# A change to a kernel

A Trainium2 kernel in raw Bass. Each change is traced through the code before it is run; then its result is given, and at the end why.

## The inputs

From the reference program:

~~~python
kernel_name = 'mk_flamingo_gated_d2_seqx_r8_944c7f'
~~~

The reference program's inputs, by name, type and shape:

~~~text
x: float32 [4, 256, 256]
ctx_2048: float32 [4, 256, 256]
mask_BxS2_ik0: int32 [4, 256]
g_xattn: float32 [2]
g_ffn: float32 [2]
L0_xattn_Wq: float32 [256, 256]
L0_xattn_bq: float32 [256]
L0_xattn_Wk: float32 [256, 256]
L0_xattn_bk: float32 [256]
L0_xattn_Wv: float32 [256, 256]
L0_xattn_bv: float32 [256]
L0_xattn_Wo: float32 [256, 256]
L0_xattn_bo: float32 [256]
L0_xattn_ln_gamma: float32 [256]
L0_xattn_ln_beta: float32 [256]
L0_xattn_residual_scale: float32 []
L0_ffn_W1: float32 [7, 256, 256]
L0_ffn_Wg: float32 [7, 256, 256]
L0_ffn_W2: float32 [7, 256, 256]
L0_ffn_Ws1: float32 [256, 256]
L0_ffn_Wsg: float32 [256, 256]
L0_ffn_Ws2: float32 [256, 256]
L0_ffn_gate_w: float32 [256, 7]
L0_ffn_gate_b: float32 [7]
L0_ffn_biases: float32 [7]
L1_xattn_Wi: float32 [768, 16]
L1_xattn_bi: float32 [16]
L1_xattn_Wf: float32 [768, 16]
L1_xattn_bf: float32 [16]
L1_xattn_ln_scale: float32 [256]
L1_ffn_w_gate: float32 [1024, 256]
L1_ffn_w_up: float32 [1024, 256]
L1_ffn_w_down: float32 [256, 1024]
~~~

## The kernel

This version passes the check below. Parts that the changes do not touch are left out, as marked.

~~~python
from contextlib import ExitStack
import numpy as np
import concourse.bass as bass
from concourse import mybir
P = 128
F32, F32R, BF16, U32, I32, F8 = (mybir.dt.float32, mybir.dt.float32r, mybir.dt.bfloat16, mybir.dt.uint32, mybir.dt.int32,
                                 mybir.dt.float8e4)
ALU = mybir.AluOpType
ACT = mybir.ActivationFunctionType
AX = mybir.AxisListType
K_TERM = (0, 0, 0, 1, 1, 1, 2, 2)
Q_TERM = (0, 1, 2, 0, 1, 2, 0, 1)
# ... lines 13 to 19 left out
    def add(self, instruction):
        instruction.then_inc(self.sem, 1)
        self.n += 1
        return self.n
    def wait(self, n=None):
        self.engine.wait_ge(self.sem, self.n if n is None else n)
# ... lines 26 to 28 left out
PROJECT_BANK = (4, 5, 6, 7, 4, 6, 7, 5)
# ... lines 30 to 41 left out
WARM = ((0, 14), (5, 46), (7, 42), (7, 8), (6, 12), (7, 6), (6, 4), (6, 4), (6, 10), (6, 6), (5, 5), (4, 7))
# ... lines 43 to 53 left out
def moved(steps, item, behind):
    rest = [x for x in steps if x != item]
    at = rest.index(behind) + 1
# ... lines 57 to 59 left out
def step_order(NX):
    st = lambda name, *ix: [(name, i) for i in (ix or (0,))]
    plan = st("key_masks") + st("ln_in", 0) + st("ln_root", 0) + st("turn", 0, 1, 2) + st("bias_turn") + st("project", 0) + st("turn", 3)
# ... lines 63 to 80 left out
    plan += st("ln_out", 1) + flat(attention(1)) + st("v_project", 1) + st("tanh")
    plan += weave(attention(2), st("turn", 8, 9)) + weave(attention(3), st("turn", 10, 11))
    end = attention_end(3)
    residual = lambda d: [st("delta_in", d) + st("delta_root", d), st("delta_mid", d) + st("delta_out", d)]
    plan += st("warm", 11) + end[0] + end[1] + st("v_project", 2) + end[2] + st("v_project", 3) + end[3] + end[4] + flat(residual(0)) + st("project", 4) + end[5]
    plan += st("project", 5, 6, 7) + flat(residual(1)) + st("score", 16, 17) + st("warm", 6) + st("ln_in", 2)
    plan += st("score", 18, 19) + st("warm", 7) + st("ln_root", 2) + st("score", 20, 21) + st("warm", 8) + st("ln_out", 2)
    plan += st("xt", 0) + st("clamp", 16, 17, 18, 19) + st("score", 22, 23) + st("route", 0)
    rest = [st("values", 4) + st("clamp", 20, 21) + st("values_copy", 4) + st("route_rank", 0), st("clamp", 22, 23) + st("route_weigh", 0)]
    def expert(k, mx=None):
        now = st("gate", 2 * k) + st("up", 2 * k)
        if k + 1 in SPLIT_STEPS:
            now += st("w_split", k + 1)
        if k:
            now += st("out", 2 * k - 2)
        if mx is not None and mx < 12:
            now += st("mx_quantise", mx)
        now += st("gate", 2 * k + 1)
        if mx is not None and mx < 12:
            now += st("mx_grids", mx)
        now += st("up", 2 * k + 1)
        if mx is not None and mx > 0:
            now += st("mx_turn", mx - 1)
        if k:
            now += st("accumulate", 2 * k - 2) + st("out", 2 * k - 1)
        return now + (st("accumulate", 2 * k - 1) if k else [])
    plan += weave(flat([expert(k) for k in range(3)]), rest + attention(6, 4) + attention(7, 4) + attention_end(7))
    plan += st("centre")
    chain = flat(residual(2)) + st("ln_in", 3) + st("ln_root", 3) + st("ln_out", 3)
    plan += moved(weave(expert(3, 0) + expert(4, 1) + expert(5, 2), chain), ("delta_out", 2), ("accumulate", 7))
    plan += weave(expert(6, 3), st("xt", 1) + st("route", 1)) + st("x_split", 1) + weave(expert(7, 4), st("route_rank", 1) + st("route_weigh", 1))
    def cells(g, first=0):
        units = []
        for j in range(4):
            w = 4 * g + j
            u = st("cell_score", w)
            if w % 16 == 0:
                u = st("cell_exponent", w) + u
            if w % 16 < 15:
                u = u + st("cell_exponent", w + 1)
            if g > first:
                if j == 1:
                    u = st("cell_values", g - 1) + u + st("cell_values_copy", g - 1)
                if j == 3:
                    u = st("turn3", g - 1) + u + st("cell_normalise", g - 1)
            if g % 4 == 0:
                u = [[], st("turn_gates", g // 4), st("spread", g // 4), st("state", g // 2)][j] + u
            if g % 4 == 1 and j == 2:
                u = st("state", g // 2 + 1) + u
            units.append(u)
        return units
    def cells_end(g):
        return [st("cell_values", g) + st("cell_values_copy", g), st("turn3", g) + st("cell_normalise", g)]
    def prepare(n):
        return st("ln_in", 4 + n) + st("ln_root", 4 + n) + st("ln_out", 4 + n) + st("xt", 2 + n) + st("q_high", 2 * n, 2 * n + 1) \
            + st("gate_rows", n) + st("gate_soft", n) + st("q_split", 2 * n) + st("gate_scan", n) + st("q_split", 2 * n + 1) + st("gate_split", n) \
            + st("gate_decay", n) + st("gate_place", n)
    def finish(n):
# ... lines 139 to 147 stand in the diff
    line = [(1, 0), (2, 1), (3, 2), (4, None), (5, 3), (6, 4), (7, 5), (8, 6), (9, 7)]
    def stage_d(j):
        def now(name, back, per_tile=False):
            item = line[j - back] if 0 <= j - back < len(line) else None
            if item is None or (per_tile and item[1] is None):
# ... lines 153 to 155 left out
        part = lambda hf: [] if tile is None else st("gate_up", 2 * tile + hf) + st("product", 2 * tile + hf)
        turn_early = j >= 2 and j - 2 < len(line) and line[j - 2] is not None and line[j - 2][1] is None
        early, late = (now("q_turn", 2), []) if turn_early else ([], now("q_turn", 2))
        return [now("last", 4, True) + early, part(0), part(1) + late, now("quantise", 0) + now("down", 3, True)]
    ready = prepare(1)
    plan += st("q_turn", 0) + ready[:3] + flat(stage_d(0)[:3]) + ready[3:] + flat(stage_d(0)[3:])
    plan += flat(stage_d(1)) + st("warm", 1) + flat(stage_d(2)[:3])
    plan += weave(flat([cells(g, 4) for g in range(4, 8)]), [[]] + stage_d(2)[3:]) + flat(cells_end(7))
    plan += weave(finish(1), stage_d(3)[:3]) + flat(stage_d(3)[3:])
    for j in range(4, len(line) + 4):
        plan += {5: st("warm", 2), 7: st("warm", 3), 9: st("warm", 4), 10: st("warm", 5)}.get(j, []) + flat(stage_d(j))
    return plan
def flamingo_layers(nc, a, out):
    B, S, D = a["x"].shape
    NT = B * S // P
    KC = D // P
    H = 16
    HD = D // H
    HC = H // KC
    NE = a["L0_ffn_W1"].shape[0]
    TOP = 3
    NI = a["L1_ffn_w_gate"].shape[0]
    HALF = 512
    NH = B * S // HALF
# ... lines 180 to 182 left out
    with ExitStack() as ctx_:
        place = {}
        def sb(name, shape, dt=F32):
            place[name] = -(-nc.sbuf_base // 32) * 32
            return ctx_.enter_context(nc.sbuf_tensor(name, shape, dt))
# ... lines 188 to 203 left out
        krep = sb("krep", [P, 2, HC, HALF], BF16)
        qrep = sb("qrep", [P, 2, HC, HALF], BF16)
# ... lines 206 to 226 left out
        identf = sb("identf", [P, P])
        identb = sb("identb", [P, P], BF16)
        tri = sb("tri", [P, P], BF16)
        sel = sb("sel", [96, 2, H], BF16)
        dexp = sb("dexp", [P, 2, 512])
        state_sb = lambda b: probs[:, b % 2, 0:4, S:S + P]
        qstate = probs[:, :, 4:6, S:S + P]
# ... lines 234 to 255 left out
        st = sb("st", [P, NT, 6])
# ... lines 257 to 264 left out
        cmp_ = sb("cmp_", [P, 2, TH, NE, NE])
        cw = sb("cw", [P, NT, NE + 1])
        gtmp = sb("gtmp", [P, 6, S])
        npart = pvs[:, :, :].rearrange("p a t -> p (a t)").bitcast(BF16)[:, 0:6 * S].rearrange("p (q t) -> p q t", q=3)
        kdecay = cmp_[:, :, :, :, :].rearrange("p a t e f -> p (a t e f)")[:, 0:D]
# ... lines 270 to 276 stand in the diff
        xqT = wexpf[:, 0:1024].bitcast(BF16).rearrange("p (c t) -> p c t", c=KC)
        inter = wexpf[:, 1024:3072].rearrange("p (r t) -> p r t", r=2)
        sil2 = wexpf[:, 3072:4096].rearrange("p (r t) -> p r t", r=2)
        q8 = parts[:, 0, 0:2, :].rearrange("p a t -> p (a t)").bitcast(F8).rearrange("p (r t) -> p r t", r=2)
        itT = wT[:, 0:2, :, :].rearrange("p w c d -> p (w c d)").bitcast(BF16).rearrange("p (r k t) -> p r k t", r=2, k=8)
# ... lines 282 to 290 left out
        dexp_slot = lambda w: dexp[:, w % 2, :] if w < 16 or w % 4 < 2 else silu_sb[:, w % 2, :]
        probs_r = sb_rounded("probs_r", [P, 2, HC, 2 * S], "probs")
# ... lines 293 to 297 left out
        bank = ctx_.enter_context(nc.psum_tensor("bank", [P, 8, 512], F32))
        part_dram = nc.dram_tensor("part_dram", (2, 4, 3, P, HALF), BF16, kind="Internal").ap()
        names = """ctx_loaded0 ctx_loaded1 x_loaded0 x_loaded1 qkb_loaded mask_loaded bv_loaded small_loaded late_loaded router_loaded gate_loaded
            idf_made idb_made vones_made consts_made gscaled tanh_done x_beta
            mask_copied later_made small_turned bias_placed mask_placed
            turned evacuated projected kmask_made key_rows0 key_rows1 query_rows0 query_rows1 v_projected v_placed
            normed xt_turned xt_evacuated ck_stored cq_stored
            scores_done exp_done clamp_done pv_done pv_copied t1_done ctx_normed t2_done t2_copied
            wo_done wo_biased
# ... lines 307 to 313 stand in the diff
        names += [f"w_loaded{i}" for i in range(4)] + [f"mx_loaded{i}" for i in range(2)]
        names += [f"{n}_loaded{i}" for n in ("wg", "w2") for i in range(WR)]
        names += [f"{n}_stacked{u}" for n in "kq" for u in range(4)]
        s = {n: sem(n) for n in names}
        block = ctx_.enter_context(nc.Block())
# ... lines 319 to 321 left out
        def stack_load(eng, dst, slot, which, unit, terms, signal):
            for g in range(8):
                src = part_dram[which, unit, terms[g]].rearrange("(j r) t -> r j t", r=16)
# ... lines 325 to 334 left out
        def group(g):
            return g // 4, g // 2 % 2, 2 * (g // 4) + g % 2, (g % 2) * S
# ... lines 337 to 346 left out
        plan = step_order(NE + 1)
        ln_order = [i for name, i in plan if name == "ln_out"]
        project_order = [i for name, i in plan if name == "project"]
# ... lines 350 to 354 left out
        def _(sp):
# ... lines 356 to 384 left out
            def up(w):
# ... lines 386 to 394 left out
            def mx_quantise(i):
# ... lines 396 to 398 left out
            def q_split(u):
                sp.wait_ge(s[f"q_split{u % 2}"], u // 2 + 1)
# ... lines 401 to 426 left out
        def _(gp):
# ... lines 428 to 433 left out
            gp.tensor_copy(identb[:, :], identf[:, :]).then_inc(s["idb_made"], 1)
# ... lines 435 to 442 left out
            def mx_quantise(i):
# ... lines 444 to 505 left out
            for u in range(4):
                n, c = u // 2, u % 2
                src, rest = ctxT[:, c, HALF * n:HALF * n + HALF], mt1
# ... lines 509 to 514 left out
                gp.tensor_tensor(parts[:, u, 2, :], rest, parts[:, u, 1, :], ALU.subtract).then_inc(s["kl1"], 1)
                gp.wait_ge(s["kl1"], u + 1)
                gp.dma_start(part_dram[1, u].rearrange("a p t -> p a t"), parts[:, u, :, :]).then_inc(s["ck_stored"], 16)
            def x_split(_):
                gp.wait_ge(s["x_high_ready"], 1)
                gp.wait_ge(s["ck_stored"], 16 * 4)
                gp.tensor_tensor(x_low[:, :, :], xnT[:, :, HALF:2 * HALF], x_high.bitcast(F32),
                                 ALU.subtract).then_inc(s["x_low_ready"], 1)
# ... lines 523 to 544 left out
            for i in range(NT):
                gp.tensor_tensor(vaug[:, i, 0:H * VS].rearrange("p (h v) -> p h v", v=VS)[:, :, 0:HD],
                                 ctx[:, i, :].rearrange("p (h v) -> p h v", v=HD), mean_of(i), ALU.subtract).then_inc(s["ctx_v_placed"], 1)
            def w_split(k):
# ... lines 549 to 551 left out
                gp.tensor_tensor(low, raw, w_high[k % 2].bitcast(F32), ALU.subtract).then_inc(s["w_low_ready"], 1)
            def q_split(u):
# ... lines 554 to 561 left out
                gp.tensor_tensor(parts[:, u, 2, :], mt1, parts[:, u, 1, :], ALU.subtract).then_inc(s["q_split1"], 1)
            def state(b):
                n = b // 2
                gp.wait_ge(s["ge_copied"], n + 1)
                if b >= 1:
                    gp.wait_ge(s["state_done"], b)
# ... lines 568 to 572 left out
                gp.tensor_tensor(heads, heads, decay.unsqueeze(2).broadcast_to([P, H, HD]), ALU.mult).then_inc(s["keys_ready"], 1)
# ... lines 574 to 578 left out
        def _(pe):
            read_by = {}
            def claim(b, reader, count):
                if b in read_by:
                    pe.wait_ge(*read_by[b])
                read_by[b] = (s[reader], count)
# ... lines 585 to 589 left out
            def warm(i):
                bk, products = WARM[i]
                pe.wait_ge(*read_by[bk])
# ... lines 593 to 595 left out
            def bias_turn(_):
                pe.wait_ge(s["qkb_loaded"], 32)
                claim(7, "bias_placed", 3)
                pe.transpose(bank[:, 7, 0:2 * KC], bias_rows, identf[0:2 * KC, 0:2 * KC]).then_inc(s["small_turned"], 1)
            def mask_turn(_):
                pe.wait_ge(s["mask_copied"], 1)
                claim(7, "mask_placed", 1)
                pe.transpose(bank[:, 7, 0:NT], mask_f, identf[0:NT, 0:NT]).then_inc(s["small_turned"], 1)
# ... lines 604 to 624 left out
            def project(u):
# ... lines 626 to 628 left out
                bk = PROJECT_BANK[u]
# ... lines 630 to 643 left out
            def score(u):
                g, jj = u // 4, u % 4
                n, c, b, col = group(g)
                bk = score_bank(u)
# ... lines 648 to 658 left out
            def values(g):
                n, c, b, _ = group(g)
# ... lines 661 to 682 left out
            def turn2(g):
                n, c, b, _ = group(g)
# ... lines 685 to 689 left out
            def wo(w):
                bk = 4 + w % 2
# ... lines 692 to 718 left out
            def half_hidden(w, bk, reader, count, done):
                k, m = w // 2, w % 2
                n = k // (NE + 1)
                claim(bk, reader, count)
                for kk in range(KC):
                    weight = wexp[:, k % WR, bk, kk, P * m:P * m + P]
                    if k not in SPLIT_STEPS:
                        terms = [(weight, xnT[:, kk, HALF * n:HALF * n + HALF])]
                    else:
                        high = w_high[k % 2][:, 4 * bk + 2 * kk + m, :]
                        low = wexp_r[:, k % WR, bk, kk, P * m:P * m + P]
                        terms = [(high, x_high[:, kk, :]), (high, x_low[:, kk, :]), (low, x_high[:, kk, :])]
                    for q, (lhs, rhs) in enumerate(terms):
                        mm = pe.matmul(bank[:, bk, :], lhs, rhs, start=(kk == 0 and q == 0),
                                       stop=(kk == KC - 1 and q == len(terms) - 1))
                mm.then_inc(s[done], 1)
            def gate(w):
# ... lines 736 to 743 left out
            def up(w):
                half_hidden(w, 1, "h_ready", w + 1, "b_done")
            def out(o):
# ... lines 747 to 749 left out
                claim(2 + pair, "x2_acc", 2 * (o + 1))
# ... lines 751 to 756 left out
            def mx_turn(i):
                pe.wait_ge(s["mx_quant"], i + 1)
                pe.wait_ge(s["idb_made"], 1)
                claim(7, "mx_evac", i + 1)
# ... lines 761 to 763 left out
            def gate_rows(n):
                pe.wait_ge(s["xt_evacuated"], 4 + 2 * n + 2)
                pe.wait_ge(s["consts_made"], 1)
                claim(6, "gate_z", n + 1)
                for kind in range(2):
                    for kk in range(4):
                        for b in (2 * n, 2 * n + 1):
                            src = (xnT if kk < 2 else ctxT)[:, kk % 2, S * b:S * b + S]
# ... lines 772 to 777 stand in the diff
                claim(7, "ge_copied", n + 1)
                r = slice(64 * n, 64 * n + 64)
                for q, (row, ch) in enumerate(((5, 0), (5, 1), (4, 0))):
                    m = pe.transpose(bank[:, 7, 64 * q:64 * q + 64], gtmp[r, row, P * ch:P * ch + P], identf[r, r])
                m.then_inc(s["ge_turned"], 1)
            def spread(n):
                pe.wait_ge(s["decay_out"], 2 * (n + 1))
                claim(6, "qstate_ready", n + 1)
                claim(7, "qstate_ready", n + 1)
                for c in range(KC):
                    for b in (2 * n, 2 * n + 1):
                        m = pe.matmul(bank[:, 6 + b % 2, P * c:P * c + P], head_rows[32 * b:32 * b + 32, c, :], gtmp[32 * b:32 * b + 32, 4, P:2 * P],
                                      start=True, stop=True)
                m.then_inc(s["decay_spread"], 1)
            def state(b):
                pe.wait_ge(s["keys_ready"], b + 1)
                claim(7, "state_ready", b + 1)
                w = HC * VS
# ... lines 796 to 798 left out
                m.then_inc(s["state_done"], 1)
            def cell_exponent(w):
                g, j = w // 4, 2 * (w % 4)
                n, c, b, _ = group(g)
                bk = cell_bank(w)[0]
                claim(bk, "d_done", w + 1)
                pe.wait_ge(s["mb_ready"], 3 * 2 * (n + 1))
                pe.matmul(bank[:, bk, :].rearrange("p (a t) -> p a t", a=4), identb[:, :], tri[:, :].unsqueeze(1).broadcast_to([P, 4, P]),
# ... lines 807 to 817 stand in the diff
                g, j = w // 4, 2 * (w % 4)
                n, c, b, col = group(g)
                bk = cell_bank(w)[1]
                claim(bk, "c_done", w + 1)
                pe.wait_ge(s[f"k_stacked{g // 2}"], 128)
                pe.wait_ge(s[f"q_stacked{g // 2}"], 128)
                slot = (g // 2) % 2
                for q in range(2):
                    for a in range(2):
                        at = slice(col + P * a, col + P * a + P)
                        m = pe.matmul(bank[:, bk, S * q + P * a:S * q + P * a + P], krep[:, slot, j + q, at], qrep[:, slot, j + q, at],
                                      start=True, stop=True)
                m.then_inc(s["qk_done"], 1)
            def cell_values(g):
                n, c, b, _ = group(g)
                pe.wait_ge(s["c_done"], 4 * (g + 1))
                pe.wait_ge(s["qstate_ready"], n + 1)
                pe.wait_ge(s["state_ready"], b + 1)
                if g == 0:
                    pe.wait_ge(s["ctx_v_placed"], NT)
                claim(6, "pvc_copied", g + 1)
                for half in range(2):
                    for kc in range(2):
                        at = S * half + P * kc
                        if kc == 1:
                            pe.matmul(bank[:, 6, at:at + P], state_sb(b)[:, 2 * c + half, :], qstate[:, c, b % 2, :],
                                      start=True, stop=False, skip_group_check=True)
                        for q in range(4):
                            j = 4 * half + q
                            h0 = (HC * c + j) * VS
                            m = pe.matmul(bank[32 * q:32 * q + 32, 6, at:at + P], vaug[:, 2 * b + kc, h0:h0 + 32],
                                          probs[:, g % 2, j, P * kc:P * kc + P], start=(kc == 0), stop=True, skip_group_check=True)
                m.then_inc(s["pvc_done"], 1)
            def turn3(g):
                pe.wait_ge(s["pvc_copied"], g + 1)
                claim(7, "h_squared", g + 1)
                turn_heads(pvs[:, g % 2, :], s["t3_done"])
            def q_turn(k):
# ... lines 856 to 860 left out
                if n is not None:
                    bk, reader, count = 6, "xqt_copied", n + 1
                else:
                    bk, reader, count = 6 + q_tile(k) % 2, "it_copied", q_tile(k) + 1
                claim(bk, reader, count)
                for q in range(8):
                    place = 4 * (q % 2) + q // 2 if n is not None else q
                    m = pe.transpose(bank[:, bk, 64 * place:64 * place + 64].bitcast(BF16),
                                     q_out[:, k % 2, P * q:P * q + P], identb[:, :])
                m.then_inc(s["q_turned"], 1)
            def gate_up(y):
                i, hf = y // 2, y % 2
                pe.wait_ge(s["xqt_copied"], i // TH + 1)
                for r, wt, reader in ((0, wgT, "sil_done"), (1, wuT, "inter_ready")):
                    claim(2 * (y % 2) + r, reader, y + 1)
# ... lines 876 to 879 left out
            def down(i):
                pe.wait_ge(s["it_copied"], i + 1)
                claim(4 + i % 2, "x_final", i + 1)
                for k in range(8):
                    m = pe.matmul(bank[:, 4 + i % 2, 0:D], itT[:, i % 2, k, :], wdT[:, k, :], start=(k == 0), stop=(k == 7))
                m.then_inc(s["dn_done"], 1)
# ... lines 886 to 892 stand in the diff
                    steps[name](i)
        @block.scalar
        def _(act):
            seq = Count(act, s["a_seq"])
            for n in range(2):
                act.dma_start(x[:, 4 * n:4 * n + 4, :], x_dram[:, 4 * n:4 * n + 4, :]).then_inc(s[f"x_loaded{n}"], 16)
                load_weight(act, 1 + 2 * n)
            def turn(f):
                act.wait_ge(s["turned"], f + 1)
                kind, *at = TURNS[f]
                if kind == "w":
                    dst = wT[:, at[0], :, :].rearrange("p c d -> p (c d)")
                else:
                    n, c = at
                    dst = (ctxT if kind == "ctx" else xnT)[:, c, HALF * n:HALF * n + HALF]
                act.activation(dst, bank[:, TURN_BANK[f], :], ACT.Copy).then_inc(s["evacuated"], 1)
            def bias_turn(_):
                act.wait_ge(s["small_turned"], 1)
                act.wait_ge(s["kmask_made"], 2)
                for parity in range(2):
                    act.activation(bkm[:, parity, :], bank[:, 7, 0:KC], ACT.Copy, scale=kmask[:, parity:parity + 1]).then_inc(s["bias_placed"], 1)
                act.activation(bqk[:, :, :].rearrange("p j c -> p (j c)"), bank[:, 7, 0:2 * KC], ACT.Copy).then_inc(s["bias_placed"], 1)
            def project(u):
# ... lines 916 to 921 left out
                if u % 2 == 1:
                    act.activation(qrows[:, c, HALF * n:HALF * n + HALF], bank[:, PROJECT_BANK[u], :], ACT.Identity,
                                   bias=bqk[:, 1, c:c + 1]).then_inc(s["query_rows1"], 1)
                    return
                for parity in range(2):
                    act.activation(krows[:, parity, c, HALF * n:HALF * n + HALF], bank[:, PROJECT_BANK[u], :], ACT.Identity,
                                   bias=bkm[:, parity, c:c + 1], scale=kmask[:, parity:parity + 1]).then_inc(s[f"key_rows{c}"], 1)
            def tanh(_):
                act.wait_ge(s["small_loaded"], 16 * 3)
                act.activation(tg[:, :], gates[:, :], ACT.Tanh).then_inc(s["tanh_done"], 1)
            def score(u):
                g, jj = u // 4, u % 4
                bk = score_bank(u)
# ... lines 935 to 939 left out
                act.activation(score_probs(u), bank[:, bk:bk + 2, :], ACT.Exp,
                               scale=1.0 / float(np.sqrt(HD))).then_inc(s["exp_done"], 1)
            def w_split(k):
# ... lines 943 to 948 left out
                act.activation(w_high[k % 2], raw, ACT.Copy).then_inc(s["w_high_ready"], 1)
            def x_split(n):
                act.wait_ge(s["xt_turned"], 2 * n + 2)
                act.wait_ge(s["xt_evacuated"], 2 * n + 2)
                act.activation(x_high, xnT[:, :, HALF * n:HALF * n + HALF], ACT.Copy).then_inc(s["x_high_ready"], 1)
            def values_copy(g):
# ... lines 955 to 957 left out
                act.activation(pvs[:, g % 2, :], bank[:, 6, :], ACT.Copy).then_inc(s["pv_copied"], 1)
            def cell_values_copy(g):
# ... lines 960 to 962 left out
                act.activation(pvs[:, g % 2, :], bank[:, 6, :], ACT.Copy).then_inc(s["pvc_copied"], 1)
            def turn2_copy(g):
                n, c, b, _ = group(g)
                act.wait_ge(s["t2_done"], g + 1)
                act.activation(xnT[:, c, S * b:S * b + S], bank[:, 7, 0:S], ACT.Copy).then_inc(s["t2_copied"], 1)
            def xt(u):
                for c in range(KC):
                    act.wait_ge(s["xt_turned"], 2 * u + c + 1)
                    act.activation(xnT[:, c, HALF * (u % 2):HALF * (u % 2) + HALF], bank[:, XT_BANK[u] + c, :],
                                   ACT.Copy).then_inc(s["xt_evacuated"], 1)
            def route(n):
                act.wait_ge(s["rexp_in"], n + 1)
                act.activation(lg[:, 1, :, :], lg[:, 0, :, :], ACT.Exp).then_inc(s["rexp_out"], 1)
            def gate(w):
# ... lines 977 to 980 left out
                act.activation(silu_sb[:, w % 2, :], bank[:, 0, :], ACT.Silu if direct else ACT.Tanh, scale=1.0 if direct else 0.5).then_inc(s["sigmoid_done"], 1)
            def mx_turn(i):
# ... lines 983 to 993 left out
                act.activation(dst, src, ACT.Copy).then_inc(s["mx_evac"], 1)
            def q_high(u):
# ... lines 996 to 998 left out
                act.activation(parts[:, u, 0, :], xnT[:, c, HALF * n:HALF * n + HALF], ACT.Copy).then_inc(s["qh1"], 1)
            def gate_soft(n):
                r = slice(64 * n, 64 * n + 64)
                act.wait_ge(s["gate_z"], n + 1)
                k = seq.add(act.activation(gtmp[r, 5, :], gtmp[r, 5, :], ACT.Exp, scale=-1.0))
                seq.wait(k)
                act.activation(gtmp[r, 5, :], gtmp[r, 5, :], ACT.Ln, bias=1.0).then_inc(s["gate_abs"], 1)
            def gate_decay(n):
                r = slice(64 * n, 64 * n + 64)
                act.wait_ge(s["decay_in"], n + 1)
                act.activation(gtmp[r, 4, 0:P], gtmp[r, 1, 0:P], ACT.Exp, scale=-1.0, bias=gtmp[r, 0, P - 1:P]).then_inc(s["decay_out"], 1)
# ... lines 1010 to 1015 stand in the diff
            def cell_exponent(w):
                bk = cell_bank(w)[0]
# ... lines 1018 to 1024 stand in the diff
                    act.wait_ge(s["h_summed"], g - 1)
                act.activation(mt[:, g % 2, 0:S].rearrange("p (t h v) -> p t h v", t=2, v=HD),
                               bank[:, 7, :].rearrange("p (t h v) -> p t h v", t=2, v=32)[:, :, :, 0:HD], ACT.Square).then_inc(s["h_squared"], 1)
            def q_turn(k):
                act.wait_ge(s["q_turned"], k + 1)
                n = q_half(k)
                if n is not None:
                    act.activation(xqT[:, :, HALF * n:HALF * n + HALF], bank[:, 6, :].bitcast(BF16).rearrange("p (c t) -> p c t", c=2),
                                   ACT.Copy).then_inc(s["xqt_copied"], 1)
# ... lines 1034 to 1037 left out
                act.activation(itT[:, i % 2, :, :].rearrange("p k t -> p (k t)"), bank[:, 6 + i % 2, :].bitcast(BF16),
                               ACT.Copy).then_inc(s["it_copied"], 1)
            def gate_up(y):
                act.wait_ge(s["gu_done"], y + 1)
                if y >= 2:
                    act.wait_ge(s["inter_ready"], y - 1)
                act.activation(sil2[:, y % 2, :], bank[:, 2 * (y % 2), :], ACT.Silu).then_inc(s["sil_done"], 1)
# ... lines 1045 to 1051 stand in the diff
        @block.vector
        def _(v):
            seq = Count(v, s["v_seq"])
            def inverse_root(y, w, u, g):
                seq.wait()
# ... lines 1057 to 1062 left out
                seq.add(v.scalar_tensor_tensor(g, u, ROOT_C, g, ALU.subtract, ALU.mult))
                seq.add(v.scalar_tensor_tensor(y, u, ROOT_C, y, ALU.subtract, ALU.mult))
# ... lines 1065 to 1067 left out
                seq.add(v.scalar_tensor_tensor(g, u, 10.0 / (3.0 * ROOT_K ** 2), u, ALU.subtract, ALU.mult))
# ... lines 1069 to 1087 left out
            def ln_out(k):
# ... lines 1089 to 1093 left out
                for i in range(i0, i0 + TH):
                    v.tensor_scalar(tok[:, i, :], x[:, i, :], mv[:, i, 0:1], ri[:, k, i - i0:i - i0 + 1], ALU.subtract,
# ... lines 1096 to 1141 left out
            def clamp(u):
                g, jj = u // 4, u % 4
                _, _, b, _ = group(g)
# ... lines 1145 to 1149 left out
            def normalise(g):
                n, c, b, _ = group(g)
# ... lines 1152 to 1161 left out
            def wo(w):
# ... lines 1163 to 1165 left out
                v.tensor_tensor(tok[:, 2 * w:2 * w + 2, :], bank[:, 4 + w % 2, :].rearrange("p (t d) -> p t d", t=2),
                                bo[:, :].unsqueeze(1).broadcast_to([P, 2, D]), ALU.add).then_inc(s["wo_biased"], 1)
# ... lines 1168 to 1196 left out
            def route(n):
# ... lines 1198 to 1201 left out
                v.tensor_tensor(lgt, bank[:, XT_BANK[n], 0:8 * TH].rearrange("p (t e) -> p t e", e=8)[:, :, 0:NE],
                                gb[:, :].unsqueeze(1).broadcast_to([P, TH, NE]), ALU.add).then_inc(s["logits_read"], 1)
# ... lines 1204 to 1206 left out
                v.tensor_tensor(lg[:, 0, :, :], lgt, bc(lgs[:, 0, :]), ALU.subtract).then_inc(s["rexp_in"], 1)
# ... lines 1208 to 1245 left out
            def up(w):
# ... lines 1247 to 1258 left out
            def accumulate(o):
# ... lines 1260 to 1269 left out
            blocks = lambda ap: ap.unsqueeze(2).broadcast_to([P, ap.shape[1], 32])
# ... lines 1271 to 1277 left out
            def mx_quantise(i):
# ... lines 1279 to 1288 left out
            def mx_grids(i):
# ... lines 1290 to 1296 left out
            def q_split(u):
# ... lines 1298 to 1301 left out
                seq.add(v.tensor_tensor(mt2, xnT[:, c, HALF * n:HALF * n + HALF], parts[:, u, 0, :], ALU.subtract))
# ... lines 1303 to 1305 left out
                v.tensor_tensor(parts[:, u, 2, :], mt2, parts[:, u, 1, :], ALU.subtract).then_inc(s["q_split0"], 1)
            def gate_rows(n):
                r = slice(64 * n, 64 * n + 64)
                row = lambda q: gtmp[r, q, :]
                v.wait_ge(s["gates_done"], n + 1)
                seq.add(v.tensor_scalar(row(0), bank[r, 6, S:2 * S], bif[r, 1:2], None, ALU.add))
                seq.add(v.tensor_scalar(row(1), bank[r, 6, 0:S], bif[r, 0:1], None, ALU.add))
# ... lines 1313 to 1315 left out
            def gate_scan(n):
                r = slice(64 * n, 64 * n + 64)
                row = lambda q: gtmp[r, q, :]
                v.wait_ge(s["gate_abs"], n + 1)
                seq.wait()
                seq.add(v.tensor_tensor_scan(row(3), row(4), row(5), 0.0, ALU.add, ALU.subtract))
                seq.wait()
                seq.add(v.tensor_tensor(row(1), row(3), row(1), ALU.subtract))
                seq.wait()
                seq.add(v.tensor_tensor_scan(row(0), row(1), row(1), 3.0e38, ALU.min, ALU.min))
                seq.wait()
                v.tensor_scalar(last_max[r, :], gtmp[r, 0, P - 1:P], -1.0, None, ALU.mult).then_inc(s["decay_in"], 1)
# ... lines 1328 to 1347 stand in the diff
                    v.wait_ge(s["pvc_done"], 4)
                queries = xnT[:, :, HALF * n:HALF * n + HALF].rearrange("p c (b t) -> p c b t", b=2)[:, :, :, P:S]
                v.tensor_tensor(qstate, queries, bank[:, 6:8, 0:S].rearrange("p b (c t) -> p c b t", c=KC),
                                ALU.mult).then_inc(s["qstate_ready"], 1)
            def state(b):
                v.wait_ge(s["state_done"], b + 1)
# ... lines 1354 to 1356 left out
                own = head_cols.rearrange("p (r h) -> p r h", r=4).unsqueeze(3).broadcast_to([P, 4, 4, VS])
                v.tensor_tensor(state_sb(b).rearrange("p r (h v) -> p r h v", v=32)[:, :, :, 0:VS], blocks, own, ALU.mult).then_inc(s["state_ready"], 1)
            def cell_score(w):
                g, j = w // 4, 2 * (w % 4)
                v.wait_ge(s["qk_done"], w + 1)
                v.wait_ge(s["d_done"], w + 1)
# ... lines 1363 to 1367 left out
                v.scalar_tensor_tensor(probs[:, g % 2, j:j + 2, 0:S], pair(bank[:, cell_bank(w)[1], :]), 1.0 / float(np.sqrt(HD)),
                                       pair(dexp_slot(w)), ALU.mult, ALU.mult).then_inc(s["c_done"], 1)
            def centre(_):
# ... lines 1371 to 1376 left out
            def cell_normalise(g):
                n, c, b, _ = group(g)
# ... lines 1379 to 1384 left out
                row = 32 * (b % 2) + HC * c
                r2 = lambda q: rsum[:, q, :].rearrange("p (t h) -> p t h", t=2)
                of_group = lambda q: hstat[:, q, n, :].rearrange("p (t h) -> p t h", h=H)[:, 2 * (b % 2):2 * (b % 2) + 2, HC * c:HC * c + HC]
                seq.add(v.scalar_tensor_tensor(r2(0), t[:, :, :, HD], -1.0, geT[:, n, 0:2, row:row + HC], ALU.mult, ALU.max))
                dst = tok[:, 2 * b:2 * b + 2, P * c:P * c + P].rearrange("p t (h v) -> p t h v", v=HD)
                seq.add(v.tensor_tensor(dst, t[:, :, :, 0:HD], lsc[:, P * c:P * c + P].rearrange("p (h v) -> p h v", v=HD).unsqueeze(1)
                                        .broadcast_to([P, 2, HC, HD]), ALU.mult))
# ... lines 1392 to 1398 left out
                v.tensor_reduce(of_group(0), mt[:, g % 2, 0:S].rearrange("p (t h v) -> p t h v", t=2, v=HD), AX.X, ALU.add).then_inc(s["h_summed"], 1)
            def cell_mid(n):
                squares, scale, var, root, u, g = (hstat[:, q, n, :] for q in range(6))
                v.wait_ge(s["h_summed"], 4 * (n + 1))
                seq.wait()
                seq.add(v.scalar_tensor_tensor(var, squares, 1.0 / HD, scale, ALU.mult, ALU.mult))
# ... lines 1405 to 1453 left out
            steps = dict(key_masks=key_masks, mask_turn=mask_turn, ln_in=ln_in, ln_root=ln_root, ln_out=ln_out, project=project,
                         v_project=v_project, tanh=tanh, clamp=clamp, normalise=normalise, wo=wo, delta_in=delta_in, delta_root=delta_root,
                         delta_mid=delta_mid, delta_out=delta_out, route=route, route_rank=route_rank, route_weigh=route_weigh, up=up, accumulate=accumulate, mx_quantise=mx_quantise, mx_grids=mx_grids,
                         q_split=q_split, gate_rows=gate_rows, gate_scan=gate_scan, gate_split=gate_split,
                         gate_place=gate_place, spread=spread, state=state, cell_score=cell_score,
# ... lines 1459 to 1482 left out
~~~

## The check

Each version is built for the chip and then run in the instruction-level simulator with its race detector on. The run must end, and the outputs must be finite and agree with the reference within bounds. A version can fail by a data race, a semaphore race, a deadlock, NaN or inf, wrong values, a read of memory that it has not written, or a refusal by the build. The simulator fills memory that was never written with NaN and refuses most reads of bytes that still belong to an earlier tile.

## Change 1, to the kernel above

~~~diff
--- before.py
+++ after.py
@@ -139,9 +139,9 @@
         return st("cell_mid", n) + st("cell_out", n) + st("ln_in", 6 + n) + st("ln_root", 6 + n) + st("ln_out", 6 + n)
     first = prepare(0)
     plan += expert(8, 5) + weave(expert(9, 6), first[:3] + [[]] + first[3:5])
-    plan += st("q_high", 1) + st("gate_rows", 0) + st("gate", 20) + st("gate_soft", 0) + st("q_split", 0, 1) + st("out", 18) + st("gate_scan", 0) + st("up", 20)
-    plan += st("accumulate", 18) + st("gate_decay", 0) + st("gate", 21) + st("gate_split", 0) + st("up", 21) + st("mx_turn", 6)
-    plan += st("gate_place", 0) + st("out", 19) + st("w_split", 11) + st("accumulate", 19) + st("mx_quantise", 7) + st("mx_grids", 7)
+    plan += st("q_high", 1) + st("gate_rows", 0) + st("gate", 20) + st("gate_soft", 0) + st("q_split", 0, 1) + st("out", 18) + st("up", 20) + st("gate_scan", 0)
+    plan += st("accumulate", 18) + st("gate_decay", 0) + st("w_split", 11) + st("gate", 21) + st("gate_split", 0) + st("up", 21) + st("mx_turn", 6)
+    plan += st("gate_place", 0) + st("out", 19) + st("turn_rows") + st("accumulate", 19) + st("mx_quantise", 7) + st("mx_grids", 7)
     plan += weave(expert(11, 8) + expert(12, 9) + expert(13, 10), flat([cells(g) for g in range(4)]) + cells_end(3))
     plan += weave(expert(14, 11) + expert(15, 12), finish(0))
     plan += st("out", 30, 31) + st("warm", 0) + st("quantise", 0) + st("accumulate", 30, 31)
@@ -270,7 +270,8 @@
         head_rows = arows[:, 3, :].rearrange("p (c t) -> p c t", c=KC)
         head_cols, last_max = wgi[:, 0, 0, 0, :], wgi[:, 0, 0, 1, 0:1]
         means = wgi[:, 1:3, :, :, :].rearrange("p r c j h -> p (r c j h)").rearrange("p (i h) -> p i h", h=H)
-        mb = sb("mb", [96, B, 2 * S], BF16)
+        mb = sb("mb", [P, B, 2 * S], BF16)
+        row_terms = mb[:, 0, S:2 * S].bitcast(F32).rearrange("p (a h) -> p a h", a=2)
         geT = sb("geT", [P, NH, 3, 64])
         hstat = arows[:, :, :].rearrange("p a t -> p (a t)")[:, 0:6 * NH * 64].rearrange("p (q n h) -> p q n h", q=6, n=NH)
         wexpf = wexp[:, :, :, :, :].rearrange("p w j c d -> p (w j c d)")
@@ -307,7 +308,7 @@
             logits_done logits_read rexp_in rexp_out a_done b_done w_high_ready w_low_ready x_high_ready x_low_ready sigmoid_done silu_ready h_ready o_done x2_acc
             mx_quant mx_turned mx_evac kl1 qh1 q_split0 q_split1 ctx_v_placed
             gates_done gate_z gate_abs em_in em_out ge_turned ge_copied mb_ready
-            decay_in decay_out decay_spread qstate_ready keys_ready state_done state_ready
+            rows_turned rows_copied decay_in decay_out decay_spread qstate_ready keys_ready state_done state_ready
             e_done d_done qk_done c_done pvc_done pvc_copied t3_done h_read h_squared h_summed means_made
             mx_scaled q_powers q_rounded q_ready last_q_ready q_turned xqt_copied gu_done sil_done inter_ready it_copied dn_done x_final out_stored
             v_seq a_seq g_seq""".split()
@@ -772,6 +773,12 @@
                             m = pe.matmul(bank[32 * b:32 * b + 32, 6, S * kind:S * kind + S], wgate[:, kk, kind, :], src,
                                           start=(kk == 0), stop=(kk == 3), skip_group_check=True)
                 m.then_inc(s["gates_done"], 1)
+            def turn_rows(_):
+                pe.wait_ge(s["decay_in"], 1)
+                claim(7, "rows_copied", 1)
+                for a in range(2):
+                    m = pe.transpose(bank[:, 7, 64 * a:64 * a + 64], gtmp[0:64, 1, P * a:P * a + P], identf[0:64, 0:64])
+                m.then_inc(s["rows_turned"], 1)
             def turn_gates(n):
                 pe.wait_ge(s["em_out"], n + 1)
                 pe.wait_ge(s["decay_out"], 2 * (n + 1))
@@ -807,11 +814,11 @@
                           start=True, stop=False, skip_group_check=True)
                 h = HC * c + j
                 for q in range(2):
-                    pe.matmul(bank[:, bk, S * q:S * q + S], sel[:, 0, h + q:h + q + 1].broadcast_to([96, P]), mb[:, b, 0:S],
-                              start=False, stop=False, skip_group_check=True)
-                for a in range(2):
+                    m = pe.matmul(bank[:, bk, S * q:S * q + S], sel[:, 0, h + q:h + q + 1].broadcast_to([96, P]), mb[0:96, b, 0:S],
+                              start=False, stop=(n == 0), skip_group_check=True)
+                for a in range(2 * n):
                     m = pe.matmul(bank[:, bk, :].rearrange("p (q t) -> p q t", q=2)[:, :, P * a:P * a + P],
-                                  mb[:, b, S + P * a:S + P * a + P], sel[:, 1, h:h + 2].unsqueeze(2).broadcast_to([96, 2, P]),
+                                  mb[0:96, b, S + P * a:S + P * a + P], sel[:, 1, h:h + 2].unsqueeze(2).broadcast_to([96, 2, P]),
                                   start=False, stop=(a == 1), skip_group_check=True)
                 m.then_inc(s["e_done"], 1)
             def cell_score(w):
@@ -886,7 +893,7 @@
             warm_up()
             steps = dict(warm=warm, bias_turn=bias_turn, mask_turn=mask_turn, turn=turn, project=project, v_project=v_project, score=score, values=values, turn1=turn1, turn2=turn2,
                          wo=wo, xt=xt, route=route, gate=gate, up=up, out=out, mx_turn=mx_turn, gate_rows=gate_rows,
-                         turn_gates=turn_gates, spread=spread, state=state, cell_exponent=cell_exponent, cell_score=cell_score,
+                         turn_rows=turn_rows, turn_gates=turn_gates, spread=spread, state=state, cell_exponent=cell_exponent, cell_score=cell_score,
                          cell_values=cell_values, turn3=turn3, q_turn=q_turn, gate_up=gate_up, down=down)
             for name, i in plan:
                 if name in steps:
@@ -1010,6 +1017,9 @@
                 act.activation(gtmp[r, 4, P:S], gtmp[r, 0, P:S], ACT.Exp, bias=last_max[r, :]).then_inc(s["decay_out"], 1)
                 act.wait_ge(s["em_in"], n + 1)
                 act.activation(gtmp[r, 5, :], gtmp[r, 2, :], ACT.Exp, scale=-1.0).then_inc(s["em_out"], 1)
+            def turn_rows(_):
+                act.wait_ge(s["rows_turned"], 1)
+                act.activation(row_terms.rearrange("p q r -> p (q r)"), bank[:, 7, 0:128], ACT.Copy, scale=-1.0).then_inc(s["rows_copied"], 1)
             def turn_gates(n):
                 act.wait_ge(s["ge_turned"], n + 1)
                 act.activation(geT[:, n, :, :].rearrange("p q r -> p (q r)"), bank[:, 7, 0:192], ACT.Copy).then_inc(s["ge_copied"], 1)
@@ -1018,7 +1028,18 @@
                 act.wait_ge(s["e_done"], w + 1)
                 if w >= 2:
                     act.wait_ge(s["c_done"], w - 1 if w < 20 else w - 3)
-                act.activation(dexp_slot(w), bank[:, bk, :], ACT.Exp).then_inc(s["d_done"], 1)
+                g, j = w // 4, 2 * (w % 4)
+                n, c, b, _ = group(g)
+                if n > 0:
+                    act.activation(dexp_slot(w), bank[:, bk, :], ACT.Exp).then_inc(s["d_done"], 1)
+                    return
+                act.wait_ge(s["rows_copied"], 1)
+                h = 32 * (b % 2) + HC * c + j
+                for q in range(2):
+                    for a in range(2):
+                        at = slice(S * q + P * a, S * q + P * a + P)
+                        k = act.activation(dexp_slot(w)[:, at], bank[:, bk, at], ACT.Exp, bias=row_terms[:, a, h + q:h + q + 1])
+                k.then_inc(s["d_done"], 1)
             def cell_normalise(g):
                 act.wait_ge(s["h_read"], g + 1)
                 if g >= 2:
@@ -1045,7 +1066,7 @@
             steps = dict(turn=turn, project=project, tanh=tanh, score=score, values_copy=values_copy, turn2_copy=turn2_copy,
                          bias_turn=bias_turn, cell_values_copy=cell_values_copy, w_split=w_split, x_split=x_split, xt=xt, route=route,
                          gate=gate, mx_turn=mx_turn, q_high=q_high, gate_soft=gate_soft, gate_decay=gate_decay,
-                         turn_gates=turn_gates, cell_exponent=cell_exponent, cell_normalise=cell_normalise, q_turn=q_turn, gate_up=gate_up)
+                         turn_rows=turn_rows, turn_gates=turn_gates, cell_exponent=cell_exponent, cell_normalise=cell_normalise, q_turn=q_turn, gate_up=gate_up)
             for name, i in plan:
                 if name in steps:
                     steps[name](i)
@@ -1328,20 +1349,21 @@
                 v.tensor_tensor(row(2), row(3), row(0), ALU.subtract).then_inc(s["em_in"], 1)
             def gate_split(n):
                 r = slice(64 * n, 64 * n + 64)
-                both = gtmp[r, 0:2, :].rearrange("p a t -> p (a t)")
-                rest = dexp[r, 0, :]
-                seq.add(v.tensor_copy(npart[r, 0, :], both))
-                seq.wait()
-                seq.add(v.tensor_tensor(rest, both, npart[r, 0, :], ALU.subtract))
-                seq.wait()
-                seq.add(v.tensor_copy(npart[r, 1, :], rest))
-                seq.wait()
-                seq.add(v.tensor_tensor(npart[r, 2, :], rest, npart[r, 1, :], ALU.subtract))
+                width = S * (1 + n)
+                terms = gtmp[r, 0:2, :].rearrange("p a t -> p (a t)")[:, 0:width]
+                rest = dexp[r, 0, 0:width]
+                seq.add(v.tensor_copy(npart[r, 0, 0:width], terms))
+                seq.wait()
+                seq.add(v.tensor_tensor(rest, terms, npart[r, 0, 0:width], ALU.subtract))
+                seq.wait()
+                seq.add(v.tensor_copy(npart[r, 1, 0:width], rest))
+                seq.wait()
+                seq.add(v.tensor_tensor(npart[r, 2, 0:width], rest, npart[r, 1, 0:width], ALU.subtract))
             def gate_place(n):
                 seq.wait()
                 for q in range(3):
                     for b in (2 * n, 2 * n + 1):
-                        v.tensor_copy(mb[32 * q:32 * q + 32, b, :], npart[32 * b:32 * b + 32, q, :]).then_inc(s["mb_ready"], 1)
+                        v.tensor_copy(mb[32 * q:32 * q + 32, b, 0:S * (1 + n)], npart[32 * b:32 * b + 32, q, 0:S * (1 + n)]).then_inc(s["mb_ready"], 1)
             def spread(n):
                 v.wait_ge(s["decay_spread"], n + 1)
                 if n == 1:
~~~

### Trace

1. Hunks, in order.
 - Plan: `gate_scan 0` moves behind `up 20`. `w_split 11` moves from behind `out 19` to before `gate 21`. A new step `turn_rows` follows `out 19`.
 - Allocation: `mb` grows from 96 to 128 partitions, and `row_terms` is a float32 view of `mb[:, 0, S:2 * S]`.
 - Semaphores `rows_turned` and `rows_copied` are added.
 - PE `turn_rows`: two transposes of `gtmp[0:64, 1, ...]` into bank 7.
 - PE `cell_exponent`: for n = 0 the two key-side matmuls vanish, and `stop` moves to the query-side matmuls.
 - PE and ACT step tables get the new name.
 - ACT `turn_rows` writes `row_terms`; ACT `cell_exponent` for n = 0 becomes four Exp pieces with a bias.
 - DVE `gate_split` and `gate_place` handle `S * (1 + n)` columns.

2. Shapes. `group` gives b = 2*(g//4) + g%2 and columns (g%2)*S in a half of 512, so S = 256, and g runs 0..7, so B = 4. `mb[:, 0, 256:512]` is 256 bf16 = 512 bytes = 128 fp32, split as a = 2, h = 64. The start is 512 bytes into the row, a multiple of 4, as the Trainium skill's operand alignment demands. Width per partition is unchanged: an allocation on 96 partitions already reserves its bytes on all 128, so no space grows.

3. Do the row terms share bytes with something written later? `gate_place(0)` now writes `mb[32*q:32*q+32, b, 0:256]` for b = 0, 1. `gate_place(1)` writes width 512 only for b = 2, 3. Nothing printed writes `mb[:, 0, 256:512]` apart from ACT `turn_rows`. The PE reads for n = 0 are `mb[0:96, b, 0:S]`. The bytes are disjoint and this closes.

4. Who writes the source before `turn_rows`? `gate_scan(0)` writes row 1 by `tensor_tensor(row(1), row(3), row(1), ALU.subtract)` under `seq.add`, then `seq.wait()`, the min scan, `seq.wait()`, and the instruction with `decay_in`. PE's `pe.wait_ge(s["decay_in"], 1)` therefore follows row 1's completion. All 64 partitions of the row are written, since `gate_rows(0)` uses r = 0:64. Later writes of row 1 come from n = 1 and touch partitions 64:128, so no write races the transposes.

5. Are the transposes legal? The input is [64, 128] fp32, the identity `identf[0:64, 0:64]`, the output [128, 64] fp32 at columns 0 and 64 of bank 7. `turn_gates` has the same form, and the operands start at partition 0. The second transpose may clear written bits of the bank but not data, and nothing accumulates there. ACT reads columns 0:128, all written on 128 partitions.

6. Bank 7 ownership. Before `turn_rows` PE runs `mx_turn 6`, which sets `read_by[7]` to (`mx_evac`, 7); `out 19` claims bank `2 + pair`. `claim(7, "rows_copied", 1)` waits for `mx_evac` 7, then records `rows_copied` 1. The next printed claim, `mx_turn 7` in `expert(11, 8)`, waits for that. ACT does `turn_rows` before `mx_turn 7` in the same plan. No collision and no cycle. `rows_turned` rises once, on the last transpose, and matmuls complete in program order by the Trainium skill's TensorE page.

7. Can the reordering deadlock?
 - DVE: `up 20`, `gate_scan 0`, `accumulate 18`. `up 20` needs PE `up 20`, which stands before the new step on PE. `gate_scan` needs `gate_abs` from ACT `gate_soft`, which follows ACT `gate 20`; that needs PE `gate 20`.
 - PE: `turn_rows` needs `gate_scan 0`, earlier on DVE than `accumulate 18`, so before anything DVE does for expert 21.
 - ACT: `gate_decay 0` needs `decay_in` and `em_in`, both from DVE `gate_scan`. That scan now waits behind `up 20`, which ACT has already fed by `gate 20`.
 - `w_split 11`: `expert` places `w_split k+1` after `up 2k` and before `gate 2k+1`. With k = 10 that is after `up 20` and before `gate 21`, exactly the new range. Its inner waits are left out, but the `gate` and `up` matmuls of the slot's previous user, expert 9 at most, ended on PE before `gate 20`.
 No cycle is found.

8. Is the arithmetic the same? `gate_decay` uses Exp with scale -1 on row 1 plus row 0's value at `P - 1`, and the query side uses row 0 minus that value. The exponent is thus row0[t] - row1[s]. The removed matmul took `mb[:, b, S + P*a + p]` as stationary and added row1[P*a + p] times `sel[:, 1, h]` to columns P*a of each q. The definition of `sel` is left out; the formula requires -1 in slot 1. The bias is `-row1` through `scale=-1.0`, at partition p and index a, so key P*a + p. This agrees.

9. Head index. Transposed column = partition of `gtmp` = 32*b + head for b = 0, 1. The bias takes `h = 32 * (b % 2) + HC * c + j`, plus q. First trip w = 0: b = 0, c = 0, j = 0, columns 0 and 1. Middle w = 7: g = 1, b = 1, c = 0, j = 6, columns 38 and 39. Last w = 15: g = 3, b = 1, c = 1, j = 6, so 32 + 8 + 6 = 46 and 47, within 64. Output columns are S*q + P*a: 0, 128, 256, 384, covering 512. All agree with `sel` column `HC * c + j`, and with `geT`'s `row = 32 * (b % 2) + HC * c`.

10. PE accumulation for n = 0. The mask matmul starts the whole bank; q = 0 and q = 1 add row 0 over columns 0:256 and 256:512, each with `stop=True`. `range(2 * n)` is empty, and `m` is now bound by the q loop, so `e_done` still rises once. For n = 1, `range(2)` restores the old path with `stop=(a == 1)`. `mb_ready` still rises 3 * 2 per n, matching `3 * 2 * (n + 1)`.

11. Are four Exp pieces covered by one `d_done`? Three of them signal nothing; only the last `k` does. DVE waits `d_done >= w + 1` and then reads all 512 columns; PE's next claim waits the same count. The Trainium skill states that ScalarE's queue is strict FIFO and that updates fire on completion; it does not spell out in-order completion for ACT as it does for matmuls. The pieces have the same size, engine and memories and run in one pipeline, so the last ends last. This closes on the hardware's order, with a small doubt about how strictly the race detector treats it. No piece reads what another writes.

12. Bias visibility on ACT. `row_terms` is written by the same engine, so a wait is needed: `act.wait_ge(s["rows_copied"], 1)` stands before the first Exp. The bias is a [128, 1] fp32 SBUF operand, which ACTIVATE takes.

13. DVE splitting. For n = 0, `terms` is [64, 256], row 0; `npart[r, q, 0:256]` is written for q = 0, 1, 2, and `gate_place` reads only 0:256. For n = 1 widths are 512, as before. `dexp[r, 0, 0:width]` as scratch finishes before `mb_ready`, hence before ACT writes `dexp` slot 0 for w = 0.

14. Forecast: no fault follows from the printed lines. The riskiest new access is the ACT read of `row_terms` as bias, closed by `act.wait_ge(s["rows_copied"], 1)` together with the disjoint columns in `gate_place`. The single `d_done` after four activations is the remaining doubt. The version is expected to pass.

Verdict before the run: it passes the check (chance of passing: 83 in 100).

### Result

The version passed the check.

## Why change 1 passed

A near version was refused by the build:

~~~text
AssertionError: ran out of SBUF while allocating tensor geT (dt.float32[128, 2, 3, 64]); need 1536B, have 1056B (base=228288, top=229344)
  line 1503, in kernel: flamingo_layers(nc, aps, out)
  line 275, in flamingo_layers: geT = sb("geT", [P, NH, 3, 64])
  line 187, in sb: return ctx_.enter_context(nc.sbuf_tensor(name, shape, dt))
~~~

From that version to this one:

~~~diff
--- before.py
+++ after.py
@@ -271,6 +271,6 @@
         head_cols, last_max = wgi[:, 0, 0, 0, :], wgi[:, 0, 0, 1, 0:1]
         means = wgi[:, 1:3, :, :, :].rearrange("p r c j h -> p (r c j h)").rearrange("p (i h) -> p i h", h=H)
-        mb = sb("mb", [96, B, 2 * S], BF16)
-        row_terms = sb("row_terms", [P, 2, 64])
+        mb = sb("mb", [P, B, 2 * S], BF16)
+        row_terms = mb[:, 0, S:2 * S].bitcast(F32).rearrange("p (a h) -> p a h", a=2)
         geT = sb("geT", [P, NH, 3, 64])
         hstat = arows[:, :, :].rearrange("p a t -> p (a t)")[:, 0:6 * NH * 64].rearrange("p (q n h) -> p q n h", q=6, n=NH)
@@ -815,9 +815,9 @@
                 h = HC * c + j
                 for q in range(2):
-                    m = pe.matmul(bank[:, bk, S * q:S * q + S], sel[:, 0, h + q:h + q + 1].broadcast_to([96, P]), mb[:, b, 0:S],
+                    m = pe.matmul(bank[:, bk, S * q:S * q + S], sel[:, 0, h + q:h + q + 1].broadcast_to([96, P]), mb[0:96, b, 0:S],
                               start=False, stop=(n == 0), skip_group_check=True)
                 for a in range(2 * n):
                     m = pe.matmul(bank[:, bk, :].rearrange("p (q t) -> p q t", q=2)[:, :, P * a:P * a + P],
-                                  mb[:, b, S + P * a:S + P * a + P], sel[:, 1, h:h + 2].unsqueeze(2).broadcast_to([96, 2, P]),
+                                  mb[0:96, b, S + P * a:S + P * a + P], sel[:, 1, h:h + 2].unsqueeze(2).broadcast_to([96, 2, P]),
                                   start=False, stop=(a == 1), skip_group_check=True)
                 m.then_inc(s["e_done"], 1)
@@ -1020,5 +1020,5 @@
             def turn_rows(_):
                 act.wait_ge(s["rows_turned"], 1)
-                act.activation(row_terms[:, :, :].rearrange("p q r -> p (q r)"), bank[:, 7, 0:128], ACT.Copy, scale=-1.0).then_inc(s["rows_copied"], 1)
+                act.activation(row_terms.rearrange("p q r -> p (q r)"), bank[:, 7, 0:128], ACT.Copy, scale=-1.0).then_inc(s["rows_copied"], 1)
             def turn_gates(n):
                 act.wait_ge(s["ge_turned"], n + 1)
~~~

The change needs 128 fp32 per partition, 512 bytes, for the negated key rows. The place where it could most easily have broken is where those bytes come from. `row_terms = mb[:, 0, S:2 * S].bitcast(F32)` takes them from columns that the new `gate_place` no longer writes for n = 0: `mb[32 * q:32 * q + 32, b, 0:S * (1 + n)]` stops at 256 for b = 0 and 1. For n = 0 the PE reads only `mb[0:96, b, 0:S]`, because `range(2 * n)` is empty. So the view shares no live byte with another writer, and `act.wait_ge(s["rows_copied"], 1)` orders the bias reads behind the copy.

The near version allocated `row_terms = sb("row_terms", [P, 2, 64])` instead, 512 bytes more. The message has `geT` needing 1536 bytes with 1056 left, 480 short. Without the 512 bytes, 1568 are left and `geT` fits with 32 to spare. Widening `mb` from 96 to 128 partitions is free: the allocator reserves a tensor's bytes on all 128 partitions. The rule that decides is the builder's SBUF limit, shown by the message (top=229344).

The trace in hindsight. The forecast was right. Steps 2 and 3 decided it: no growth per partition, and disjoint columns of `mb`. Recounted: 256 bf16 are 512 bytes, 128 fp32; head columns end at 47 of 64; four pieces cover 512 columns. No step's conclusion is false, but at least two details are wrong or unsupported. Step 7 speaks of expert 21: `gate` 21 and `up` 21 belong to expert 10, as `expert(k)` issues 2k and 2k + 1. Step 6 names `mx_turn` 7 as the next claim of bank 7: `turn_gates` 0, in the second unit of `cells(0)`, claims it too and is woven into the same experts, so it may come first. The definition of `weave` is left out, and either claim waits for `rows_copied`. Step 7 rested on left-out lines of `w_split`, step 8 on the unseen definition of `sel`, and step 11 on an inference about the order in which ACT activations complete; the pass settles these for the simulator only. How the single `d_done` behind four activations fares on a chip is not run.

To carry over. When a change needs a new SBUF buffer in a nearly full kernel, check whether it is a fresh allocation or a view, and for a view, that every write and read of the host tensor either misses its columns or is ordered against the view's accesses.
